# A change to a kernel

A Trainium2 kernel in raw Bass. Each change is traced through the code before it is run; then its result is given, and at the end why.

## The inputs

From the reference program:

~~~python
kernel_name = 'mk_vit_tower_d1_tok_img256_r4_ecae91'
~~~

The reference program's inputs, by name, type and shape:

~~~text
x: float32 [32, 64, 64, 1]
L0_tok_p_w: float32 [3, 32]
L0_tok_p_b: float32 [32]
L0_tok_fw1: float32 [4, 32, 32, 12, 12, 2]
L0_tok_fw2: float32 [4, 32, 32, 12, 12, 2]
L0_tok_w_w: float32 [4, 32, 32]
L0_tok_w_b: float32 [4, 32]
L0_tok_bn_g: float32 [4, 32]
L0_tok_bn_b: float32 [4, 32]
L0_tok_q_w: float32 [32, 1]
L0_tok_q_b: float32 [1]
L0_attn_W_qkv: float32 [192, 64]
L0_attn_b_qkv: float32 [192]
L0_attn_kln_w: float32 [16, 1, 4]
L0_attn_kln_b: float32 [16, 1, 4]
L0_attn_vln_w: float32 [16, 1, 4]
L0_attn_vln_b: float32 [16, 1, 4]
L0_attn_W_proj: float32 [64, 64]
L0_attn_b_proj: float32 [64]
L0_ffn_Wr: float32 [64, 64]
L0_ffn_br: float32 [64]
L0_ffn_W1: float32 [64, 64, 128]
L0_ffn_b1: float32 [64, 128]
L0_ffn_W2: float32 [64, 128, 64]
L0_ffn_b2: float32 [64, 64]
~~~

## The kernel

This version passes the check below. Parts that the changes do not touch are left out, as marked.

~~~python
import concourse.bass as bass
from concourse import mybir
from contextlib import ExitStack
import numpy as np
B, S, CH, LAYERS = 32, 64, 32, 4
QG, JN = 4, 8
KX, KY = 24, 12
KG = KX // QG
GM = KG * KY * 2
NPIX = S * S
CW = 512
NC = NPIX // CW
YF = KY * 2
XB = 4
MK = 6
MSTEPS = KG * KY // MK
EPS = 1e-5
EXPERTS, TOKENS = 64, B * S
SLOT_TILES = 2 * TOKENS // 128 + EXPERTS
PCOLS = 128 + 3
def constants():
    f = np.float64
# ... lines 23 to 53 left out
    grid = np.stack([np.repeat(lin, S), np.tile(lin, S), np.ones(NPIX, np.float32)])
    mask = np.kron(np.eye(16), np.ones((4, 4))) / S
    iota = np.tile(np.arange(64), (128, 1))
# ... lines 57 to 62 left out
def vit_tower(nc, x, lift_w, fw1, fw2, w_w, scales, q_w, q_b, W_qkv, b_qkv, kln_w, kln_b, vln_w, vln_b,
              W_proj, b_proj, Wr, br, wexp, b2, c_tri, c_pid, c_fy, c_fx, c_tx, c_ty, c_ident, c_avg, c_grid, c_mask, c_iota,
              c_f1, c_f2, c_gs,
              slots_x, slots_y, pixels_out, spectra_x, spectra_y, out):
    fp32 = mybir.dt.float32
    ALU = mybir.AluOpType
    ACT = mybir.ActivationFunctionType
    ctx = ExitStack()
    with ctx:
        def sb(name, shape, dt=fp32):
            return ctx.enter_context(nc.sbuf_tensor(name, shape, dt))
        def sem(name):
            return ctx.enter_context(nc.semaphore(name))
        big = sb("big", [128, JN, NPIX])
        modes = sb("modes", [128, B * GM])
        wmode = sb("wmode", [128, CH, GM])
        work = sb("work", [128, 8896])
        xmode = modes[:, :].rearrange("p (b f) -> p b f", b=B)
        z1t = modes[0:96, 0:2048].rearrange("p (s n) -> p s n", s=4)
        vch = work[:, 0:2048].rearrange("p (s n) -> p s n", s=4)
        vt = work[:, 2048:4096].rearrange("p (s n) -> p s n", s=4)
        cy_ = work[:, 4096:5632]
        dx_ = work[:, 5632:7168]
        xj = work[:, 8320:8896]
        xrow = work[0:4, 0:4608]
        xin = work[:, 4608:5632].rearrange("p (n y) -> p n y", n=B // 2)
        xk = work[0:64, 5632:7168]
        xs_ = work[0:96, 7168:7360].rearrange("p (m f) -> p m f", m=8)
        gsum = work[:, 7360:7504]
        f1, f2 = work[:, 7504:7600], work[0:64, 7600:7648].rearrange("p (a f) -> p a f", a=2)
        gspec = work[0:12, 7648:7792]
        typix = modes[0:103, 2048:4096].rearrange("p (s n) -> p s n", s=2)
        z1mix = modes[0:103, 0:2048].rearrange("p (s n) -> p s n", s=4)
        ymode = work[:, 0:4608].rearrange("p (b f) -> p b f", b=B)
        wring = work[:, 4608:7680].rearrange("p (s m c) -> p s m c", s=2, c=128)
        xslot = work[:, 7680:8896].rearrange("p (s n) -> p s n", s=2)
        xring = xslot[:, :, 32:].rearrange("p s (m t b) -> p s m t b", m=MK, t=3)
        z1 = work[:, 4608:6144]
        yq = work[:, 6144:6720]
        stats = work[:, 8064:8448].rearrange("p (n s) -> p n s", s=6)
        yp = work[:, 7488:8064]
        yt = work[0:96, 6720:7488]
        wflat = wmode[:, :, :].rearrange("p o f -> p (o f)")
        flat = big[:, :, :].rearrange("p j n -> p (j n)")
        pos = [0]
        def tail(n, rows=128):
            pos[0] += n
            return flat[0:rows, pos[0] - n:pos[0]]
        TT = 16
        res = tail(1024)
        xn, xc, sq = tail(1024), tail(2048), tail(2048)
        red, red2, red3 = tail(512), tail(512), tail(512)
        kv = tail(2048)
        xt, rt = tail(2048, 65), tail(2048, 65)
        qt, kvm, ct = tail(2048, 64), tail(2048, 64), tail(2048, 64)
        gl, lg, comb = tail(1024), tail(1024), tail(1024)
        mx, ixf, gate = tail(128), tail(128), tail(64)
        acc = tail(1024)
        first, second, chosen = tail(1024), tail(1024), tail(1024)
        before = tail(17 * 64)
        pos_ = xc[:, 0:1024]
        ntile, base = tail(64), tail(64)
        run = [tail(128), tail(128)]
        slotf, texf = tail(32), tail(1)
        ones_m = tail(128)
        xg = wflat[:, 3072:4096].rearrange("p (s n) -> p s n", s=4)
        xgt = tail(1024).rearrange("p (s n) -> p s n", s=2)
        hid = tail(1024).rearrange("p (s n) -> p s n", s=2)
        yg = tail(512).rearrange("p (s n) -> p s n", s=2)
        ysel = [gl, lg]
        assert pos[0] <= JN * NPIX
        wpos = [0]
        def tailw(n, rows):
            wpos[0] += n
            return modes[0:rows, wpos[0] - n:wpos[0]]
        wqkv, wproj, wroute = tailw(192, 65), tailw(64, 65), tailw(64, 65)
        b2all, mask, iota, lnwb = tailw(64, 64), tailw(64, 64), tailw(64, 128), tailw(256, 128)
        tri, pid = tailw(128, 128), tailw(1, 128)
        wt = wflat[:, 0:3072].rearrange("p (s k n) -> p s k n", s=4, k=4)
        qscaled = sb("qscaled", [128, 32])
        shift = work[:, 8192:8320]
        proj = work[:, 0:8192].rearrange("p (j h n) -> p j h n", j=JN, h=2)
        ixs = sb("ixs", [128, 128], mybir.dt.uint32)
        slot = sb("slot", [128, 32], mybir.dt.uint32)
        texp = sb("texp", [1, 128], mybir.dt.int32)
        fy, fx = sb("fy", [128, 48]), sb("fx", [128, 48])
        tx, ty = sb("tx", [96, 256]), sb("ty", [96, 256])
        ident, avg = sb("ident", [128, 128]), sb("avg", [128, 128])
        liftx = work[0:4, 7792:7920]
        liftg = work[0:12, 7920:8048]
        liftt = sb("liftt", [128, 7])
        lmix = sb("lmix", [7, 128])
        params = sb("params", [128, LAYERS, PCOLS])
        cur = sb("cur", [128, PCOLS])
        bn = sb("bn", [128, 16])
        qcol = sb("qcol", [128, 32])
        qb = sb("qb", [128, 1])
        qbias = sb("qbias", [128, 1])
        banks = [ctx.enter_context(nc.psum_tensor(f"bank{i}", [128, 512], fp32)) for i in range(8)]
        PA, PB, PC, PD = banks[0:2], banks[2:4], banks[4:6], banks[6:8]
        consts_in = sem("consts_in")
        zeroed = sem("zeroed")
        a_full, b_full, c_full, d_full = sem("a_full"), sem("b_full"), sem("c_full"), sem("d_full")
        a_free, b_free, c_free, d_free = sem("a_free"), sem("b_free"), sem("c_free"), sem("d_free")
        first_in, rows_in, pix_in = sem("first_in"), sem("rows_in"), [sem("pix_in0"), sem("pix_in1")]
        xs_ready, lmix_ready = sem("xs_ready"), sem("lmix_ready")
        v_ready, v_copied = sem("v_ready"), sem("v_copied")
        v_free = sem("v_free")
        x_sent, x_in = sem("x_sent"), sem("x_in")
        y_sent = sem("y_sent")
        pads_clear = sem("pads_clear")
        w_in, w_used = sem("w_in"), sem("w_used")
        cur_ready = sem("cur_ready")
        ring_clear = sem("ring_clear")
        exp_dve, exp_act = sem("exp_dve"), sem("exp_act")
        y_done = sem("y_done")
        yq_in, yp_ready = sem("yq_in"), sem("yp_ready")
        stat_done = sem("stat_done")
        bn_chain, bn_mm, bn_sq, bn_done = sem("bn_chain"), sem("bn_mm"), sem("bn_sq"), sem("bn_done")
        pool_past, dve_past, pe_past = sem("pool_past"), sem("dve_past"), sem("pe_past")
        out_sent, q_prep = sem("out_sent"), sem("q_prep")
        tail_in, ones_set, tail_chain = sem("tail_in"), sem("ones_set"), sem("tail_chain")
        pixels_sent, res_in, xn_ready, xt_full, xt_ready = sem("pixels_sent"), sem("res_in"), sem("xn_ready"), sem("xt_full"), sem("xt_ready")
        var_ready, std_ready = sem("var_ready"), sem("std_ready")
        kv_full, q_full, qt_ready, kv_taken, kv_ready = (sem("kv_full"), sem("q_full"), sem("qt_ready"),
                                                         sem("kv_taken"), sem("kv_ready"))
        kvm_full, kvm_ready, att_full, rt_ready = sem("kvm_full"), sem("kvm_ready"), sem("att_full"), sem("rt_ready")
        proj_full, gelu_ready, lg_full, lg_taken = sem("proj_full"), sem("gelu_ready"), sem("lg_full"), sem("lg_taken")
        dif_ready, exp_ready, comb_ready = sem("dif_ready"), sem("exp_ready"), sem("comb_ready")
        ct_full, ct_ready, bias_full, acc_ready = sem("ct_full"), sem("ct_ready"), sem("bias_full"), sem("acc_ready")
        slots_zeroed, chosen_ready, tot_full = sem("slots_zeroed"), sem("chosen_ready"), sem("tot_full")
        texf_ready, texr_full, texp_ready, slot_ready = (sem("texf_ready"), sem("texr_full"), sem("texp_ready"),
                                                         sem("slot_ready"))
        scattered = sem("scattered")
        wt_in, xg_in = [sem(f"wt_in{s}") for s in range(4)], [sem(f"xg_in{s}") for s in range(4)]
        yg_out = [sem("yg_out0"), sem("yg_out1")]
        xg_turned, xgt_ready, hid_full, hid_ready = sem("xg_turned"), sem("xgt_ready"), sem("hid_full"), sem("hid_ready")
        yg_full, yg_ready = sem("yg_full"), sem("yg_ready")
        gathered, sum_ready = [sem("gathered0"), sem("gathered1")], sem("sum_ready")
        A0, B0, C0, D0 = 2, 2, 2, 14
        AM, AI, AF = MSTEPS, 32, 64
        BI, BF = 32, 64
        CI, CF = 48, 32
        DI, DF = 48, 16
        AL, BL, CL, DL = AM + AI + AF, BI + BF, CI + CF, DI + DF
        GROUPS = SLOT_TILES // 4
        NFIRST = 16 * (5 + 2 * QG)
        NCONST = 16 * (5 * QG + 6 + 1)
        XJ = 16 * QG
        block = ctx.enter_context(nc.Block())
        @block.sync
        def _(sp):
            sp.dma_start(f1, c_f1).then_inc(first_in, 16)
            for a in range(2):
                sp.dma_start(xin[a * 64:(a + 1) * 64], x.rearrange("(n a) x y o -> a x n (y o)", a=2)[a]).then_inc(first_in, 16)
            sp.dma_start(f2, c_f2.rearrange("(a y) f -> y a f", a=2)).then_inc(first_in, 16)
            sp.dma_start(gspec, c_gs).then_inc(first_in, 16)
            sp.wait_ge(zeroed, 5)
            for g in range(QG):
                r = slice(g * CH, (g + 1) * CH)
                sp.dma_start(liftx[g:g + 1, r], lift_w[0:1, :]).then_inc(first_in, 16)
                sp.dma_start(liftg[g * 3:g * 3 + 3, r], lift_w[1:4, :]).then_inc(first_in, 16)
            def load_weights(l):
                for g in range(QG):
                    fw = (fw1, fw2)[g // 2]
                    k0 = (g % 2) * GM
                    sp.dma_start(wmode[g * CH:(g + 1) * CH, :, :], fw[l, :, :, k0:k0 + GM]).then_inc(w_in, 16)
            def send_spectra(l):
                def send(j):
                    sp.wait_ge(d_free, D0 + l * DL + DI + j * 2 + 4)
                    sp.dma_start(spectra_x[bass.ds(j, 1)].rearrange("a p f -> (a p) f"), xj[:, :]).then_inc(x_sent, 16)
                def fetch(j):
                    sp.wait_ge(x_sent, (l * JN + j + 2) * 16)
                    src = spectra_x[bass.ds(j, 1)].rearrange("a (q c) f -> c (a q) f", q=QG)
                    for g in range(QG):
                        sp.dma_start(xmode[g * CH:(g + 1) * CH, :, :].rearrange("p (q j) f -> p j q f", q=QG)[:, j],
                                     src[:, :, g * GM:(g + 1) * GM]).then_inc(x_in, 16)
                with sp.Fori(0, JN) as j:
                    send(j)
                    fetch(j)
            def send_mixed(j):
                sp.dma_start(spectra_y[bass.ds(j, 1)].rearrange("a p q f -> (a p) q f"),
                             ymode.rearrange("p (q j) f -> p j q f", q=QG)[:, j]).then_inc(y_sent, 16)
            def fetch_mixed(l, j, sent=JN):
                sp.wait_ge(y_sent, (l * JN + sent) * 16)
                src = spectra_y[bass.ds(j, 1)].rearrange("a (g o) q f -> o (a q) g f", g=QG)
                for q in range(QG):
                    sp.dma_start(yq[q * CH:(q + 1) * CH, :].rearrange("p (g f) -> p g f", g=QG),
                                 src[:, q, :, :]).then_inc(yq_in, 16)
            xv = x.rearrange("(q j) (k r) y o -> j k q (r y o)", q=QG, k=4)
            gv = c_grid.rearrange("p (k n) -> k p n", k=4)
            def pixels(j, k):
                sp.dma_start(typix[96:100, k % 2, :], xv[j, k]).then_inc(pix_in[k % 2], 16)
                sp.dma_start(typix[100:103, k % 2, :], gv[k]).then_inc(pix_in[k % 2], 16)
# ... lines 257 to 265 left out
            for dst, src in ((fy, c_fy), (fx, c_fx), (tx, c_tx), (ty, c_ty), (ident, c_ident), (avg, c_avg)):
                sp.dma_start(dst[:, :], src).then_inc(consts_in, 16)
            sp.dma_start(qb[:, :], q_b.rearrange("(a c) -> a c", a=1).broadcast_to([128, 1])).then_inc(consts_in, 16)
            sp.wait_ge(xs_ready, 1)
# ... lines 270 to 279 left out
            def first_group(j, last):
                if not last:
                    sp.wait_ge(yp_ready, j + 1)
                    fetch_mixed(0, j + 1)
                for k in range(2):
                    sp.wait_ge(b_full, B0 + j * 4 + k + 1)
                    pixels(j, k + 2)
                if not last:
                    for k in range(2):
                        sp.wait_ge(b_full, B0 + j * 4 + k + 3)
                        pixels(j + 1, k)
# ... lines 291 to 293 left out
            def rest_of_layer(l):
                sp.wait_ge(a_free, A0 + l * AL + AM + 2)
                send_mixed(0)
                fetch_mixed(l, 0, 1)
                with sp.Fori(1, JN) as j:
                    send_mixed(j)
                with sp.Fori(0, JN - 1) as j:
                    sp.wait_ge(yp_ready, l * JN + j + 1)
                    fetch_mixed(l, j + 1)
            def next_layer(l):
                sp.wait_ge(w_used, l + 1)
                load_weights(l + 1)
                send_spectra(l)
# ... lines 307 to 312 left out
            for dst, src in ((wqkv[0:64, :], W_qkv), (wqkv[64:65, :], b_qkv.rearrange("(a n) -> a n", a=1)),
                             (wproj[0:64, :], W_proj), (wproj[64:65, :], b_proj.rearrange("(a n) -> a n", a=1)),
                             (wroute[0:64, :], Wr), (wroute[64:65, :], br.rearrange("(a n) -> a n", a=1)),
                             (b2all, b2), (mask, c_mask), (iota, c_iota), (tri, c_tri), (pid, c_pid)):
                sp.dma_start(dst, src).then_inc(tail_in, 16)
            for n, src in enumerate((kln_w, vln_w, kln_b, vln_b)):
                sp.dma_start(lnwb[:, n * 64:(n + 1) * 64],
                             src.rearrange("h (a o) d -> a (h o d)", a=1).broadcast_to([128, 64])).then_inc(tail_in, 16)
            sp.wait_ge(b_free, B0 + LAYERS * BL - BF + JN * 2 + 2)
            pv = pixels_out.rearrange("(q j) (h r n) -> r q j h n", q=QG, h=2, r=4)
# ... lines 323 to 329 left out
            def experts(i, s):
                return nc.values_load_multi_w_load_instructions(texp[0:1, bass.ds(i * 16 + s * 4, 8)],
                                                                engines=(mybir.EngineType.SP,), min_val=0,
                                                                max_val=EXPERTS - 1)[1]
            def weights(s, es):
                for k in range(4):
                    sp.dma_start(wt[:, s, k, :], wexp[bass.ds(es[k], 1), :, :].rearrange("e p n -> (e p) n")).then_inc(wt_in[s], 16)
# ... lines 337 to 352 left out
        def _(pool):
# ... lines 354 to 364 left out
            def clear_ring(l):
                pool.sem_inc(pool_past, 1)
                pool.memset(xslot[:, :, 0:32], 0.0).then_inc(pads_clear, 1)
                pool.wait_ge(pads_clear, l + 1)
                pool.sem_inc(pool_past, 1)
                pool.memset(work[:, 4608:7680], 0.0).then_inc(ring_clear, 1)
            pool.wait_ge(x_in, JN * XJ)
            clear_ring(0)
# ... lines 373 to 378 left out
            for n, (dst, value) in enumerate(fills):
                if n:
                    pool.wait_ge(ones_set, n)
                pool.memset(dst, value).then_inc(ones_set, 1)
            pool.wait_ge(slots_zeroed, 32)
            pool.wait_ge(slot_ready, 1)
            for k in range(2):
                for t in range(TT):
                    pool.indirect_dma_start(slots_x, bass.IndirectOffsetOnAxis(ap=slot[:, k * TT + t:k * TT + t + 1], axis=0),
                                            xn[:, t * 64:(t + 1) * 64], None).then_inc(scattered, 16)
            def send(i, s):
                pool.wait_ge(yg_ready, i * 2 + s + 3)
                pool.dma_start(slots_y[bass.ds((i * 2 + s) * 512, 512), :].rearrange("(k p) n -> p k n", k=4),
                               yg[:, s, :].rearrange("p (k n) -> p k n", k=4)).then_inc(yg_out[s], 16)
# ... lines 393 to 403 left out
        def _(act):
            act.wait_ge(consts_in, NCONST)
            def forward(l):
                def apply(j, c):
                    act.wait_ge(v_free, (l * JN + j) * NC + c + 1)
                    act.wait_ge(v_copied, (l * JN + j) * NC + c + 1)
                    act.activation(vch[:, c % 4, :], big[:, j, c * CW:(c + 1) * CW], ACT.Relu, bias=bn[:, 9:10],
                                   scale=bn[:, 8:9]).then_inc(v_ready, 1)
                def cy_out(j, c):
                    act.wait_ge(b_full, B0 + l * BL + BI + j * NC + c + 1)
                    act.activation(cy_.rearrange("p (f x) -> p f x", f=YF)[:, :, c * 8:(c + 1) * 8],
                                   PB[c % 2][:, 0:192].rearrange("p (x f) -> p f x", x=8), ACT.Copy).then_inc(b_free, 1)
                def x_out(j, h):
                    act.wait_ge(d_full, D0 + l * DL + DI + j * 2 + h + 1)
                    dst = xj.rearrange("p (k y r) -> p y k r", k=KX, y=KY)[:, h * 6:h * 6 + 6]
                    act.activation(dst, PD[h][:, 0:288].rearrange("p (y k r) -> p y k r", y=6, k=KX),
                                   ACT.Copy).then_inc(d_free, 1)
                def group(j, last):
                    for c in range(NC):
                        if c < NC - 3:
                            apply(j, c + 3)
                        elif not last:
                            apply(j + 1, c - (NC - 3))
                        if c == 0:
                            act.wait_ge(c_free, C0 + l * CL + CI + j * 4 + 2)
                        cy_out(j, c)
                    act.wait_ge(x_sent, (l * JN + j + 1) * 16)
                    x_out(j, 0)
                    x_out(j, 1)
# ... lines 433 to 437 left out
            def mixing(l):
                act.wait_ge(x_in, (l + 1) * JN * XJ)
                def xs(k, h):
                    act.wait_ge(a_full, A0 + l * AL + k * 2 + h - 1)
                    src = xmode[:, :, bass.ds(k * YF + h * 12, 12)].rearrange("p b (m r) -> p m r b", r=2)
                    act.activation(xring[:, h, :, 0, :], src[:, :, 1, :], ACT.Copy, scale=-1.0).then_inc(exp_act, 1)
                    act.activation(xring[:, h, :, 1, :], src[:, :, 0, :], ACT.Copy).then_inc(exp_act, 1)
                    act.activation(xring[:, h, :, 2, :], src[:, :, 1, :], ACT.Copy).then_inc(exp_act, 1)
                def y_out(k, h):
                    act.wait_ge(a_full, A0 + l * AL + k * 2 + h + 1)
                    dst = ymode[:, :, bass.ds(k * YF + h * 12, 12)].rearrange("p b m -> p m b")
                    act.activation(dst, PA[h][:, 32:416].rearrange("p (m b) -> p m b", b=B), ACT.Copy).then_inc(a_free, 1)
                xs(0, 0)
                with act.Fori(0, KG - 1) as k:
# ... lines 452 to 458 left out
            def inverse(l):
                def z1_out(j, p):
                    if p == 0:
                        act.wait_ge(d_full, D0 + l * DL + j * 6)
                    act.wait_ge(c_full, C0 + l * CL + j * 6 + p + 1)
                    dst = z1.rearrange("p (x f) -> p x f", f=YF)[:, :, p * 4:p * 4 + 4]
                    act.activation(dst, PC[p % 2][:, 0:256].rearrange("p (x f) -> p x f", f=4),
                                   ACT.Copy).then_inc(c_free, 1)
                def u_out(j, c):
                    full, free, P, base = ((a_full, a_free, PA, A0 + l * AL + AM), (b_full, b_free, PB, B0 + l * BL))[c % 2]
                    act.wait_ge(full, base + j * 4 + c // 2 + 1)
                    act.activation(big[:, j, c * CW:(c + 1) * CW], P[(c // 2) % 2][:, :], ACT.Identity,
                                   bias=cur[:, 128:129]).then_inc(free, 1)
                for p in range(6):
                    z1_out(0, p)
                def group(j, last):
                    for c in range(NC):
                        u_out(j, c)
                        if c >= 4 and c < 7 and not last:
                            z1_out(j + 1, 2 * (c - 4))
                            z1_out(j + 1, 2 * (c - 4) + 1)
                with act.Fori(0, JN - 1) as j:
                    group(j, False)
                group(JN - 1, True)
            def norm(l):
                act.wait_ge(bn_sq, 2 * l + 1)
                act.activation(bn[:, 5:6], bn[:, 4:5], ACT.Sqrt).then_inc(bn_sq, 1)
            with act.Fori(0, LAYERS - 1) as l:
                mixing(l)
                act.wait_ge(cur_ready, l + 1)
                act.wait_ge(slots_zeroed, 32)
                inverse(l)
                norm(l)
                act.wait_ge(bn_done, l + 1)
                forward(l)
            mixing(LAYERS - 1)
            act.wait_ge(cur_ready, LAYERS)
            inverse(LAYERS - 1)
            norm(LAYERS - 1)
            act.wait_ge(ring_clear, LAYERS + 1)
            b0 = B0 + LAYERS * BL - BF
            with act.Fori(0, JN) as j:
                for h in range(2):
                    act.wait_ge(v_free, j * NC + (LAYERS - 1) * JN * NC + h * 4 + 8)
                    act.activation(proj[:, j, h, :], PB[h][:, :], ACT.Identity, bias=qbias[:, 0:1]).then_inc(b_free, 1)
            def deviation(n, scale, bias):
                act.wait_ge(var_ready, n)
                act.activation(red3[:, 0:bias], red2[:, 0:bias], ACT.Sqrt, scale=scale).then_inc(std_ready, 1)
            def xt_out(n):
                for b in range(4):
                    act.wait_ge(xt_full, n * 4 + b + 1)
                    act.activation(xt[0:64, b * 512:(b + 1) * 512], (PB + PC)[b][0:64, :], ACT.Copy).then_inc(xt_ready, 1)
            deviation(1, 1.0, TT)
            xt_out(0)
            for b in range(4):
                act.wait_ge(q_full, b + 1)
                act.activation(qt[:, b * 512:(b + 1) * 512], (PC + PD)[b][0:64, :], ACT.Copy).then_inc(qt_ready, 1)
            deviation(2, 1.0 / 3, 512)
            for b in range(2):
                act.wait_ge(proj_full, b + 1)
                act.activation(gl[:, b * 512:(b + 1) * 512], PA[b][:, :], ACT.Gelu).then_inc(gelu_ready, 1)
            deviation(3, 1.0, TT)
            xt_out(1)
            act.wait_ge(dif_ready, 1)
            act.activation(gate[:, 16:32], gate[:, 0:16], ACT.Exp).then_inc(exp_ready, 1)
            def tokens(i, s):
                rows = slots_x[bass.ds((i * 4 + s) * 512, 512), :].rearrange("(k p) n -> p k n", k=4)
                act.dma_start(xg[:, s, :].rearrange("p (k n) -> p k n", k=4), rows).then_inc(xg_in[s], 16)
            def turned(i, s, last=False):
                act.wait_ge(xg_turned, i * 4 + s + 1)
                act.activation(xgt[0:64, s % 2, :], PA[s % 2][0:64, :], ACT.Copy).then_inc(xgt_ready, 1)
                if not last:
                    tokens(i + 1, s)
            def units(i, s):
                act.wait_ge(hid_full, i * 4 + s + 1)
                act.activation(hid[:, s % 2, :], PB[s % 2][:, :], ACT.Relu).then_inc(hid_ready, 1)
            def group(i, s, last, ahead=False):
                if s < 2 or not last:
                    act.wait_ge(hid_full, i * 4 + s + 1)
                    turned(i + (s + 2) // 4, (s + 2) % 4, last or (ahead and s >= 2))
                if s < 3 or not last:
                    act.wait_ge(yg_full, i * 4 + s + 1)
                    units(i + (s + 1) // 4, (s + 1) % 4)
            act.wait_ge(scattered, 32 * 16)
            for s in range(4):
                tokens(0, s)
            turned(0, 0)
            turned(0, 1)
            units(0, 0)
            with act.Fori(0, GROUPS // 4 - 2) as i:
                for s in range(4):
                    group(i, s, False)
# ... lines 551 to 555 left out
        def _(dve):
            for s, n in ((a_free, 2), (b_free, 2), (c_free, 2), (d_free, 2), (v_free, 4), (v_copied, 4),
                         (yg_ready, 2), (hid_ready, 1), (yg_full, 1)):
                dve.sem_inc(s, n)
            def forward(l):
                with dve.Fori(0, JN) as j:
                    for c in range(NC):
                        dve.wait_ge(a_full, A0 + l * AL + AM + AI + j * NC + c + 1)
                        dve.wait_ge(b_full, B0 + l * BL + BI + j * NC + c - 3)
                        dve.tensor_copy(vt[:, c % 4, :], PA[c % 2][:, :]).then_inc(a_free, 1)
                        dve.tensor_copy(big[:, j, c * CW:(c + 1) * CW], vch[:, c % 4, :]).then_inc(v_copied, 1)
                    dve.wait_ge(d_full, D0 + l * DL + DI + j * 2)
                    for n in range(4):
                        dve.wait_ge(c_full, C0 + l * CL + CI + j * 4 + n + 1)
                        dve.tensor_copy(dx_[:, n * 384:(n + 1) * 384], PC[n % 2][:, 0:384]).then_inc(c_free, 1)
            def mixing(l):
# ... lines 572 to 574 left out
                with dve.Fori(0, KG) as k:
                    for h in range(2):
                        dve.wait_ge(a_full, A0 + l * AL + k * 2 + h - 1)
                        for g in range(QG):
                            r = slice(g * CH, (g + 1) * CH)
                            src = wmode[r, :, bass.ds(k * YF + h * 12, 12)].rearrange("p o m -> p m o")
                            dve.tensor_copy(wring[r, h, :, r], src).then_inc(exp_dve, 1)
                dve.wait_ge(exp_dve, (l + 1) * MSTEPS * QG)
                dve.sem_inc(w_used, 1)
            def first_mix():
                dve.wait_ge(a_full, A0 + AM)
                dve.tensor_copy(z1mix[96:103].rearrange("p s (k n) -> p (s k) n", k=4),
                                lmix[:, :].unsqueeze(1).to_broadcast([7, 16, 128])).then_inc(lmix_ready, 1)
                dve.tensor_copy(typix[0:96].rearrange("p s (k n) -> p (s k) n", k=4),
                                ty[:, :].unsqueeze(1).to_broadcast([96, 8, 256])).then_inc(lmix_ready, 1)
            def inverse(l):
                def yt_out(j, n):
                    if n == 0:
                        dve.wait_ge(c_full, C0 + l * CL + j * 6)
                    dve.wait_ge(d_full, D0 + l * DL + j * 6 + n + 1)
                    dve.tensor_copy(yt[:, n * 384:(n + 1) * 384], PD[n][0:96, 0:384]).then_inc(d_free, 1)
                def z1t_out(j, s):
                    dve.wait_ge(d_full, D0 + l * DL + j * 6 + 2 + s + 1)
                    dve.tensor_copy(z1t[:, s, :], PD[s % 2][0:96, :]).then_inc(d_free, 1)
                def take(j, c):
                    free, base = ((a_free, A0 + l * AL + AM), (b_free, B0 + l * BL))[c % 2]
                    dve.wait_ge(free, base + j * 4 + c // 2 + 3)
                    dve.bn_stats(stats[:, bass.ds(j * NC + c, 1), :],
                                 big[:, j, c * CW:(c + 1) * CW]).then_inc(stat_done, 1)
                def regroup(j):
                    dve.wait_ge(yq_in, (l * JN + j + 1) * XJ)
                    dve.wait_ge(d_full, D0 + l * DL + j * 6 - 4)
                    dve.sem_inc(dve_past, 1)
                    dve.tensor_copy(yp.rearrange("p (y k f) -> p k y f", y=KY // 2, k=KX),
                                    yq.rearrange("p (k y f) -> p k y f", k=KX, y=KY // 2)).then_inc(yp_ready, 1)
# ... lines 610 to 612 left out
                def group(j, last):
# ... lines 614 to 624 left out
                    take(j, 3)
                    if not last:
                        yt_out(j + 1, 1)
                    for c in range(4, NC):
# ... lines 629 to 632 left out
            def norm(l):
                n = [0]
                def step(ins):
                    n[0] += 1
                    ins.then_inc(bn_chain, 1)
                    dve.wait_ge(bn_chain, l * 8 + n[0])
                dve.wait_ge(stat_done, (l + 1) * JN * NC)
                dve.sem_inc(dve_past, 1)
                dve.bn_aggr(bn[:, 0:2], stats[:, :, :]).then_inc(bn_mm, 1)
                dve.wait_ge(bn_mm, l * 4 + 2)
                step(dve.tensor_copy(bn[:, 2:3], PD[0][:, 0:1]))
                step(dve.tensor_tensor(bn[:, 3:4], bn[:, 0:1], bn[:, 2:3], ALU.subtract))
                step(dve.tensor_tensor(bn[:, 3:4], bn[:, 3:4], bn[:, 3:4], ALU.mult))
                dve.tensor_tensor(bn[:, 3:4], bn[:, 3:4], bn[:, 1:2], ALU.add).then_inc(bn_mm, 1)
                dve.wait_ge(bn_mm, l * 4 + 4)
                dve.tensor_scalar(bn[:, 4:5], PD[0][:, 1:2], EPS, None, ALU.add).then_inc(bn_sq, 1)
                dve.wait_ge(bn_sq, 2 * l + 2)
                step(dve.reciprocal(bn[:, 6:7], bn[:, 5:6]))
                step(dve.tensor_tensor(bn[:, 8:9], bn[:, 6:7], cur[:, 129:130], ALU.mult))
                step(dve.tensor_tensor(bn[:, 7:8], bn[:, 2:3], bn[:, 8:9], ALU.mult))
                step(dve.tensor_tensor(bn[:, 9:10], cur[:, 130:131], bn[:, 7:8], ALU.subtract))
                step(dve.tensor_copy(bn[:, 10:11], bn[:, 9:10]))
                dve.sem_inc(bn_done, 1)
            for n, (P, full, free, k) in enumerate(((PA, a_full, a_free, 0), (PA, a_full, a_free, 1),
                                                    (PB, b_full, b_free, 0), (PB, b_full, b_free, 1))):
                dve.wait_ge(full, k + 1)
                dst = xk.rearrange("p (f n a) -> p f n a", f=2 * KX, n=B // 2)[:, :, n * 4:(n + 1) * 4, :]
                dve.tensor_copy(dst, P[k][0:64, 0:384].rearrange("p (n f a) -> p f n a", n=4, f=2 * KX)).then_inc(free, 1)
            dve.wait_ge(c_full, 1)
            dve.tensor_copy(gsum, PC[0][:, 0:GM]).then_inc(c_free, 1)
            dve.wait_ge(c_full, 2)
            dve.tensor_copy(xs_, PC[1][0:96, 0:192].rearrange("p (m f) -> p m f", m=8)).then_inc(c_free, 1)
            dve.wait_ge(c_free, 4)
            dve.sem_inc(xs_ready, 1)
            for n in range(2 * KG):
                k, b = slice((n // 2) * YF, (n // 2 + 1) * YF), slice((n % 2) * 16, (n % 2 + 1) * 16)
                dve.wait_ge(d_full, n + 1)
                dve.tensor_tensor(xmode[:, b, k], PD[n % 2][:, 0:384].rearrange("p (b f) -> p b f", b=16),
                                  gsum[:, k].unsqueeze(1).to_broadcast([128, 16, YF]), ALU.add).then_inc(d_free, 1)
            dve.wait_ge(d_free, 14)
            dve.sem_inc(x_sent, 16)
            dve.sem_inc(x_in, JN * XJ)
            for n in range(2):
                dve.wait_ge(d_full, 13 + n)
                dve.tensor_copy(lmix[:, n * 64:(n + 1) * 64], PD[n][0:7, 0:64]).then_inc(d_free, 1)
            mixing(0)
            first_mix()
            inverse(0)
            norm(0)
            forward(0)
            with dve.Fori(1, LAYERS - 1) as l:
                mixing(l)
                inverse(l)
                norm(l)
                forward(l)
            mixing(LAYERS - 1)
            inverse(LAYERS - 1)
            norm(LAYERS - 1)
            dve.tensor_scalar(qscaled[:, :], qcol[:, :], bn[:, 8:9], None, ALU.mult).then_inc(q_prep, 1)
            dve.tensor_copy(shift[:, :], bn[:, 9:10].to_broadcast([128, 128])).then_inc(q_prep, 1)
            dve.wait_ge(q_prep, 3)
            dve.tensor_scalar(qbias[:, :], PD[0][:, 2:3], qb[:, 0:1], None, ALU.add).then_inc(ring_clear, 1)
            n = [0]
            def step(ins):
                n[0] += 1
                ins.then_inc(tail_chain, 1)
                dve.wait_ge(tail_chain, n[0])
            def spread(a, k):
                return a.unsqueeze(2).to_broadcast([a.shape[0], a.shape[1], k])
            def grouped(a, k):
                return a.rearrange("p (g k) -> p g k", k=k)
            def normalise(src, dst, groups, k, scale, add, turn):
                width = groups * k
                s, c, w = grouped(src, k), grouped(xc[:, 0:width], k), grouped(sq[:, 0:width], k)
                step(dve.tensor_reduce(red[:, 0:groups], s, mybir.AxisListType.X, ALU.add))
                step(dve.tensor_scalar(red[:, 0:groups], red[:, 0:groups], 1.0 / k, None, ALU.mult))
                step(dve.tensor_tensor(c, s, spread(red[:, 0:groups], k), ALU.subtract))
                step(dve.tensor_tensor(w, c, c, ALU.mult))
                step(dve.tensor_reduce(red2[:, 0:groups], w, mybir.AxisListType.X, ALU.add))
                if scale is not None:
                    step(dve.tensor_scalar(red2[:, 0:groups], red2[:, 0:groups], scale, EPS, ALU.mult, ALU.add))
                dve.sem_inc(var_ready, 1)
                dve.wait_ge(std_ready, turn)
                if scale is None:
                    step(dve.tensor_scalar(red3[:, 0:groups], red3[:, 0:groups], add, None, ALU.add))
                step(dve.reciprocal(red3[:, 0:groups], red3[:, 0:groups]))
                step(dve.tensor_tensor(grouped(dst, k), c, spread(red3[:, 0:groups], k), ALU.mult))
            dve.wait_ge(res_in, 64)
            normalise(res, xn, TT, 64, 1.0 / 64, 0.0, 1)
            dve.sem_inc(xn_ready, 1)
            for b in range(4):
                dve.wait_ge(kv_full, b + 1)
                step(dve.tensor_copy(kv[:, b * 512:(b + 1) * 512], (PA + PB)[b][:, :]))
            normalise(kv, kv, 512, 4, None, EPS, 2)
            dve.wait_ge(tail_in, 15 * 16)
            kv3 = kv.rearrange("p (t n) -> p t n", t=TT)
            for n0_, op in ((0, ALU.mult), (1, ALU.add)):
                wb = lnwb[:, n0_ * 128:(n0_ + 1) * 128].unsqueeze(1).to_broadcast([128, TT, 128])
                step(dve.tensor_tensor(kv3, kv3, wb, op))
            dve.sem_inc(kv_ready, 1)
            for q in range(QG):
                dve.wait_ge(kvm_full, q + 1)
                step(dve.tensor_tensor(grouped(kvm[:, q * 512:(q + 1) * 512], 64), grouped((PA + PB)[q][0:64, :], 64),
                                       mask.unsqueeze(1).to_broadcast([64, JN, 64]), ALU.mult))
            dve.sem_inc(kvm_ready, 1)
            for b in range(4):
                dve.wait_ge(att_full, b + 1)
                dve.tensor_tensor(rt[0:64, b * 512:(b + 1) * 512], (PC + PD)[b][0:64, :], xt[0:64, b * 512:(b + 1) * 512],
                                  ALU.add).then_inc(rt_ready, 1)
            step(dve.tensor_tensor(res, res, xn, ALU.add))
            dve.wait_ge(gelu_ready, 2)
            step(dve.tensor_tensor(res, res, gl, ALU.add))
            normalise(res, xn, TT, 64, 1.0 / 64, 0.0, 3)
            dve.sem_inc(xn_ready, 1)
            for b in range(2):
                dve.wait_ge(lg_full, b + 1)
                step(dve.tensor_copy(lg[:, b * 512:(b + 1) * 512], PA[b][:, :]))
            for t in range(TT):
                top = dve.max(mx[:, t * 8:t * 8 + 8], lg[:, t * 64:t * 64 + 64])
            step(top)
            for t in range(TT):
                top = dve.max_index(ixs[:, t * 8:t * 8 + 8], mx[:, t * 8:t * 8 + 8], lg[:, t * 64:t * 64 + 64])
            step(top)
            step(dve.tensor_copy(ixf, ixs[:, :]))
            m8, i8 = grouped(mx, 8), grouped(ixf, 8)
            it = iota.unsqueeze(1).to_broadcast([128, TT, 64])
            f3, s3, c3 = grouped(first, 64), grouped(second, 64), grouped(comb, 64)
            step(dve.tensor_tensor(f3, it, i8[:, :, 0:1].to_broadcast([128, TT, 64]), ALU.is_equal))
            step(dve.tensor_tensor(s3, it, i8[:, :, 1:2].to_broadcast([128, TT, 64]), ALU.is_equal))
            step(dve.tensor_tensor(chosen, first, second, ALU.add))
            dve.sem_inc(chosen_ready, 1)
            step(dve.tensor_tensor(gate[:, 0:16], m8[:, :, 1], m8[:, :, 0], ALU.subtract))
            dve.sem_inc(dif_ready, 1)
            dve.wait_ge(ones_set, 8)
            dve.wait_ge(tot_full, 1)
            for t in range(TT):
                step(dve.tensor_tensor(before[:, (t + 1) * 64:(t + 2) * 64], before[:, t * 64:(t + 1) * 64],
                                       PC[t // 8][:, (t % 8) * 64:(t % 8 + 1) * 64], ALU.add))
            step(dve.tensor_scalar(base, before[:, TT * 64:(TT + 1) * 64], 1.0 / 128, None, ALU.mult))
            step(dve.tensor_tensor(grouped(sq[:, 0:1024], 16), spread(base, 16),
                                   iota[:, 0:16].unsqueeze(1).to_broadcast([128, 64, 16]), ALU.is_gt))
            step(dve.tensor_reduce(ntile, grouped(sq[:, 0:1024], 16), mybir.AxisListType.X, ALU.add))
            step(dve.tensor_copy(run[0][:, 64:128], ntile))
            for k in range(6):
                a, b = run[k % 2], run[(k + 1) % 2]
                step(dve.tensor_tensor(b[:, 64:128], a[:, 64:128], a[:, 64 - 2 ** k:128 - 2 ** k], ALU.add))
            ends = run[0][:, 64:128]
            step(dve.tensor_scalar(sq[:, 0:64], ends, pid[:, 0:1], None, ALU.is_le))
            step(dve.tensor_reduce(texf, sq[:, 0:64], mybir.AxisListType.X, ALU.add))
            step(dve.tensor_scalar(texf, texf, float(EXPERTS - 1), None, ALU.min))
            dve.sem_inc(texf_ready, 1)
            step(dve.tensor_tensor(base, ends, ntile, ALU.subtract))
            step(dve.tensor_scalar(base, base, 128.0, None, ALU.mult))
            for b in range(2):
                step(dve.tensor_tensor(pos_[:, b * 512:(b + 1) * 512], PB[b][:, :], before[:, b * 512:(b + 1) * 512], ALU.add))
            dve.wait_ge(texr_full, 1)
            dve.tensor_copy(texp[0:1, :], PD[0][0:1, 0:128]).then_inc(texp_ready, 1)
            step(dve.tensor_tensor(grouped(pos_, 64), grouped(pos_, 64), base.unsqueeze(1).to_broadcast([128, TT, 64]), ALU.add))
            for n_, hot in enumerate((first, second)):
                step(dve.tensor_tensor(sq[:, 0:1024], pos_, hot, ALU.mult))
                step(dve.tensor_reduce(slotf[:, n_ * TT:(n_ + 1) * TT], grouped(sq[:, 0:1024], 64), mybir.AxisListType.X, ALU.add))
            dve.tensor_copy(slot[:, :], slotf).then_inc(slot_ready, 1)
            dve.wait_ge(exp_ready, 1)
            step(dve.tensor_scalar(gate[:, 32:48], gate[:, 16:32], 1.0, None, ALU.add))
            step(dve.reciprocal(gate[:, 48:64], gate[:, 32:48]))
            step(dve.tensor_tensor(gate[:, 32:48], gate[:, 16:32], gate[:, 48:64], ALU.mult))
            step(dve.tensor_tensor(f3, f3, spread(gate[:, 48:64], 64), ALU.mult))
            step(dve.tensor_tensor(s3, s3, spread(gate[:, 32:48], 64), ALU.mult))
            step(dve.tensor_tensor(comb, first, second, ALU.add))
            dve.sem_inc(comb_ready, 1)
            def outputs(i, s, wait=True):
                dve.wait_ge(yg_full, i * 4 + s + 2)
                if wait:
                    dve.wait_ge(yg_out[s % 2], i * 32 + (s // 2) * 16)
                dve.tensor_copy(yg[:, s % 2, :], PC[s % 2][:, 0:256]).then_inc(yg_ready, 1)
# ... lines 808 to 812 left out
            for b in range(4):
                dve.wait_ge(ct_full, b + 1)
                dve.tensor_copy(ct[:, b * 512:(b + 1) * 512], (PB + PC)[b][0:64, :]).then_inc(ct_ready, 1)
            for b in range(2):
                dve.wait_ge(bias_full, b + 1)
                s_ = slice(b * 512, (b + 1) * 512)
                step(dve.tensor_tensor(acc[:, s_], PD[b][:, :], res[:, s_], ALU.add))
            for b in range(2):
                s_ = slice(b * 512, (b + 1) * 512)
                dve.wait_ge(gathered[b], 16 * 16)
                for k, g0 in ((0, 48), (1, 32)):
                    y = grouped(ysel[k][:, s_], 64)
                    step(dve.tensor_tensor(y, y, spread(gate[:, g0 + b * 8:g0 + b * 8 + 8], 64), ALU.mult))
                    step(dve.tensor_tensor(acc[:, s_], acc[:, s_], ysel[k][:, s_], ALU.add))
                dve.sem_inc(sum_ready, 1)
        @block.tensor
        def _(pe):
# ... lines 830 to 854 left out
            def forward(l):
                fa, fb, fc, fd = A0 + l * AL + AM + AI, B0 + l * BL + BI, C0 + l * CL + CI, D0 + l * DL + DI
                def turn(j, c):
                    pe.wait_ge(v_ready, (l * JN + j) * NC + c + 1)
                    pe.wait_ge(a_free, fa + j * NC + c + 1)
                    for n in range(4):
                        last = pe.transpose(PA[c % 2][:, n * 128:(n + 1) * 128], vch[:, c % 4, n * 128:(n + 1) * 128],
                                            ident[:, :])
                    last.then_inc(a_full, 1)
                def rows(j, c):
                    pe.wait_ge(a_free, fa + j * NC + c + 3)
                    pe.wait_ge(b_free, fb + j * NC + c + 1)
                    for n in range(4):
                        last = pe.matmul(PB[c % 2][:, n * 48:(n + 1) * 48], vt[:, c % 4, n * 128:(n + 1) * 128], fy[:, :],
                                         start=True, stop=True)
                    last.then_inc(b_full, 1)
                    pe.wait_ge(a_full, fa + j * NC + c + 1)
                    pe.sem_inc(v_free, 1)
# ... lines 873 to 888 left out
                def group(j, last):
                    for c in range(NC):
                        rows(j, c)
                        if c < NC - 2:
                            turn(j, c + 2)
                        elif not last:
                            turn(j + 1, c - (NC - 2))
                    columns(j)
# ... lines 897 to 914 left out
            def inverse(l, first):
                dbase = D0 + l * DL
                def spectra(j, n):
                    if n == 0:
                        pe.wait_ge(yp_ready, l * JN + j + 1)
                    pe.wait_ge(d_free, dbase + j * 6 + n + 1)
                    for k in range(3):
                        last = pe.transpose(PD[n][0:96, k * 128:(k + 1) * 128], yp[:, (n * 3 + k) * 96:(n * 3 + k + 1) * 96], ident[:, :])
                    last.then_inc(d_full, 1)
                def columns(j, p):
                    pe.wait_ge(d_free, dbase + j * 6 + p // 3 + 3)
                    pe.wait_ge(c_free, C0 + l * CL + j * 6 + p + 1)
                    pe.matmul(PC[p % 2][:, 0:256], yt[:, p * 128:(p + 1) * 128], tx[:, :], start=True,
                              stop=True).then_inc(c_full, 1)
                def turn(j, s):
                    pe.wait_ge(c_free, C0 + l * CL + j * 6 + 8)
                    pe.wait_ge(d_free, dbase + j * 6 + 2 + s + 1)
                    for k in range(4):
                        g = s * 4 + k
                        last = pe.transpose(PD[s % 2][0:96, k * 128:(k + 1) * 128], z1[:, g * 96:(g + 1) * 96], ident[:, :])
                    last.then_inc(d_full, 1)
# ... lines 936 to 985 left out
            def norm(l):
                pe.wait_ge(bn_mm, l * 4 + 1)
                pe.matmul(PD[0][:, 0:1], avg[:, :], bn[:, 0:1], start=True, stop=True).then_inc(bn_mm, 1)
                pe.wait_ge(bn_mm, l * 4 + 3)
                pe.matmul(PD[0][:, 1:2], avg[:, :], bn[:, 3:4], start=True, stop=True).then_inc(bn_mm, 1)
# ... lines 991 to 1012 left out
            pe.wait_ge(b_free, B0 + LAYERS * BL - BF + JN * 2 + 2)
            def tokens_to_columns(src, banks_, full):
                for t in range(TT):
                    last = pe.transpose(banks_[t // 4][0:64, (t % 4) * 128:(t % 4 + 1) * 128], src[:, t * 64:(t + 1) * 64],
                                        ident[:, :])
                    if t % 4 == 3:
                        last.then_inc(full, 1)
            pe.wait_ge(xn_ready, 1)
            tokens_to_columns(xn, PB + PC, xt_full)
            pe.wait_ge(tail_in, 15 * 16)
            pe.wait_ge(ones_set, 2)
            pe.wait_ge(xt_ready, 4)
# ... lines 1025 to 1074 left out
            pe.matmul(PD[0][0:1, 0:128], texf[:, 0:1], ident[:, :], start=True, stop=True).then_inc(texr_full, 1)
            def turn(i, s):
                pe.wait_ge(xg_in[s], i * 16 + 16)
                pe.sem_inc(pe_past, 1)
                for k in range(4):
                    last = pe.transpose(PA[s % 2][0:64, k * 128:(k + 1) * 128], xg[:, s, k * 64:(k + 1) * 64], ident[:, :])
                last.then_inc(xg_turned, 1)
            def hidden(i, s):
                pe.wait_ge(wt_in[s], i * 64 + 64)
                pe.wait_ge(xgt_ready, i * 4 + s + 1)
                for k in range(4):
                    last = pe.matmul(PB[s % 2][:, k * 128:(k + 1) * 128], wt[:, s, k, 64:192],
                                     xgt[:, s % 2, k * 128:(k + 1) * 128], start=True, stop=True)
                last.then_inc(hid_full, 1)
            def outputs(i, s):
                pe.wait_ge(hid_ready, i * 4 + s + 2)
                pe.wait_ge(yg_ready, i * 4 + s + 1)
                for k in range(4):
                    last = pe.matmul(PC[s % 2][:, k * 64:(k + 1) * 64], hid[:, s % 2, k * 128:(k + 1) * 128],
                                     wt[:, s, k, 0:64], start=True, stop=True)
                last.then_inc(yg_full, 1)
            def group(i, s, last):
                if s < 2 or not last:
                    pe.wait_ge(xgt_ready, i * 4 + s + 1)
                    turn(i + (s + 2) // 4, (s + 2) % 4)
                if s < 3 or not last:
                    pe.wait_ge(hid_ready, i * 4 + s + 1)
                    hidden(i + (s + 1) // 4, (s + 1) % 4)
                outputs(i, s)
# ... lines 1104 to 1120 left out
_INS = ['x', 'L0_tok_p_w', 'L0_tok_p_b', 'L0_tok_fw1', 'L0_tok_fw2', 'L0_tok_w_w', 'L0_tok_w_b', 'L0_tok_bn_g',
# ... lines 1122 to 1124 left out
def kernel(**inputs):
# ... lines 1126 to 1130 left out
    def give(name, a):
        arrays[name] = a
        args.append(nc.dram_tensor(name, a.shape, _mybir.dt.from_np(a.dtype), kind="ExternalInput").ap())
# ... lines 1134 to 1158 left out
    for name in ("slots_x", "slots_y"):
        args.append(nc.dram_tensor(name, (SLOT_TILES * 128, 64), _mybir.dt.float32, kind="Internal").ap())
    args.append(nc.dram_tensor("pixels_out", (B, NPIX), _mybir.dt.float32, kind="Internal").ap())
    args.append(nc.dram_tensor("spectra_x", (JN, QG * CH, QG * GM), _mybir.dt.float32, kind="Internal").ap())
    args.append(nc.dram_tensor("spectra_y", (JN, QG * CH, QG, GM), _mybir.dt.float32, kind="Internal").ap())
    args.append(nc.dram_tensor("out_0", (B, S, S), _mybir.dt.float32, kind="ExternalOutput").ap())
# ... lines 1165 to 1168 left out
~~~

## The check

Each version is built for the chip and then run in the instruction-level simulator with its race detector on. The run must end, and the outputs must be finite and agree with the reference within bounds. A version can fail by a data race, a semaphore race, a deadlock, NaN or inf, wrong values, a read of memory that it has not written, or a refusal by the build. The simulator fills memory that was never written with NaN and refuses most reads of bytes that still belong to an earlier tile.

## Change 1, to the kernel above

~~~diff
--- before.py
+++ after.py
@@ -183,7 +183,7 @@
         out_sent, q_prep = sem("out_sent"), sem("q_prep")
         tail_in, ones_set, tail_chain = sem("tail_in"), sem("ones_set"), sem("tail_chain")
         pixels_sent, res_in, xn_ready, xt_full, xt_ready = sem("pixels_sent"), sem("res_in"), sem("xn_ready"), sem("xt_full"), sem("xt_ready")
-        var_ready, std_ready = sem("var_ready"), sem("std_ready")
+        var_ready, std_ready, sq_ready = sem("var_ready"), sem("std_ready"), sem("sq_ready")
         kv_full, q_full, qt_ready, kv_taken, kv_ready = (sem("kv_full"), sem("q_full"), sem("qt_ready"),
                                                          sem("kv_taken"), sem("kv_ready"))
         kvm_full, kvm_ready, att_full, rt_ready = sem("kvm_full"), sem("kvm_ready"), sem("att_full"), sem("rt_ready")
@@ -511,6 +511,9 @@
             deviation(1, 1.0, TT)
             xt_out(0)
             for b in range(4):
+                act.wait_ge(kv_taken, b + 1)
+                act.activation(sq[:, b * 512:(b + 1) * 512], xc[:, b * 512:(b + 1) * 512], ACT.Square).then_inc(sq_ready, 1)
+            for b in range(4):
                 act.wait_ge(q_full, b + 1)
                 act.activation(qt[:, b * 512:(b + 1) * 512], (PC + PD)[b][0:64, :], ACT.Copy).then_inc(qt_ready, 1)
             deviation(2, 1.0 / 3, 512)
@@ -701,30 +704,40 @@
                 return a.unsqueeze(2).to_broadcast([a.shape[0], a.shape[1], k])
             def grouped(a, k):
                 return a.rearrange("p (g k) -> p g k", k=k)
-            def normalise(src, dst, groups, k, scale, add, turn):
-                width = groups * k
-                s, c, w = grouped(src, k), grouped(xc[:, 0:width], k), grouped(sq[:, 0:width], k)
-                step(dve.tensor_reduce(red[:, 0:groups], s, mybir.AxisListType.X, ALU.add))
-                step(dve.tensor_scalar(red[:, 0:groups], red[:, 0:groups], 1.0 / k, None, ALU.mult))
-                step(dve.tensor_tensor(c, s, spread(red[:, 0:groups], k), ALU.subtract))
+            def over_deviation(dst, groups, k):
+                step(dve.reciprocal(red3[:, 0:groups], red3[:, 0:groups]))
+                step(dve.tensor_tensor(grouped(dst, k), grouped(xc[:, 0:groups * k], k), spread(red3[:, 0:groups], k),
+                                       ALU.mult))
+            def normalise(src, dst, turn):
+                c, w = grouped(xc[:, 0:1024], 64), grouped(sq[:, 0:1024], 64)
+                step(dve.tensor_reduce(red[:, 0:TT], grouped(src, 64), mybir.AxisListType.X, ALU.add))
+                step(dve.tensor_scalar(red[:, 0:TT], red[:, 0:TT], 1.0 / 64, None, ALU.mult))
+                step(dve.tensor_tensor(c, grouped(src, 64), spread(red[:, 0:TT], 64), ALU.subtract))
                 step(dve.tensor_tensor(w, c, c, ALU.mult))
-                step(dve.tensor_reduce(red2[:, 0:groups], w, mybir.AxisListType.X, ALU.add))
-                if scale is not None:
-                    step(dve.tensor_scalar(red2[:, 0:groups], red2[:, 0:groups], scale, EPS, ALU.mult, ALU.add))
+                step(dve.tensor_reduce(red2[:, 0:TT], w, mybir.AxisListType.X, ALU.add))
+                step(dve.tensor_scalar(red2[:, 0:TT], red2[:, 0:TT], 1.0 / 64, EPS, ALU.mult, ALU.add))
                 dve.sem_inc(var_ready, 1)
                 dve.wait_ge(std_ready, turn)
-                if scale is None:
-                    step(dve.tensor_scalar(red3[:, 0:groups], red3[:, 0:groups], add, None, ALU.add))
-                step(dve.reciprocal(red3[:, 0:groups], red3[:, 0:groups]))
-                step(dve.tensor_tensor(grouped(dst, k), c, spread(red3[:, 0:groups], k), ALU.mult))
+                over_deviation(dst, TT, 64)
+            dve.wait_ge(tail_in, 15 * 16)
+            w4 = grouped(wqkv[:, 64:192], 4)
+            step(dve.tensor_reduce(red[0:65, 0:32], w4, mybir.AxisListType.X, ALU.add))
+            step(dve.tensor_scalar(red[0:65, 0:32], red[0:65, 0:32], 0.25, None, ALU.mult))
+            step(dve.tensor_tensor(w4, w4, spread(red[0:65, 0:32], 4), ALU.subtract))
             dve.wait_ge(res_in, 64)
-            normalise(res, xn, TT, 64, 1.0 / 64, 0.0, 1)
+            normalise(res, xn, 1)
             dve.sem_inc(xn_ready, 1)
             for b in range(4):
                 dve.wait_ge(kv_full, b + 1)
-                step(dve.tensor_copy(kv[:, b * 512:(b + 1) * 512], (PA + PB)[b][:, :]))
-            normalise(kv, kv, 512, 4, None, EPS, 2)
-            dve.wait_ge(tail_in, 15 * 16)
+                dve.tensor_copy(xc[:, b * 512:(b + 1) * 512], (PA + PB)[b][:, :]).then_inc(kv_taken, 1)
+            for b in range(4):
+                dve.wait_ge(sq_ready, b + 1)
+                step(dve.tensor_reduce(red2[:, b * 128:(b + 1) * 128], grouped(sq[:, b * 512:(b + 1) * 512], 4),
+                                       mybir.AxisListType.X, ALU.add))
+            dve.sem_inc(var_ready, 1)
+            dve.wait_ge(std_ready, 2)
+            step(dve.tensor_scalar(red3[:, 0:512], red3[:, 0:512], EPS, None, ALU.add))
+            over_deviation(kv, 512, 4)
             kv3 = kv.rearrange("p (t n) -> p t n", t=TT)
             for n0_, op in ((0, ALU.mult), (1, ALU.add)):
                 wb = lnwb[:, n0_ * 128:(n0_ + 1) * 128].unsqueeze(1).to_broadcast([128, TT, 128])
@@ -742,7 +755,7 @@
             step(dve.tensor_tensor(res, res, xn, ALU.add))
             dve.wait_ge(gelu_ready, 2)
             step(dve.tensor_tensor(res, res, gl, ALU.add))
-            normalise(res, xn, TT, 64, 1.0 / 64, 0.0, 3)
+            normalise(res, xn, 3)
             dve.sem_inc(xn_ready, 1)
             for b in range(2):
                 dve.wait_ge(lg_full, b + 1)
~~~

### Trace

1. The hunks, in order.
   - Semaphores: `sq_ready` is new, beside `var_ready` and `std_ready`.
   - ACT, after `xt_out(0)`: four waits on `kv_taken`, each followed by a `Square` from `xc[:, b*512:(b+1)*512]` to the same columns of `sq`, incrementing `sq_ready`.
   - DVE helpers: `normalise` is narrowed to 16 groups of 64, and `over_deviation` holds its last two operations.
   - DVE, new block before `dve.wait_ge(res_in, 64)`: the `tail_in` wait moves up; `red[0:65, 0:32]` is written, and `wqkv[:, 64:192]` is centred in place.
   - DVE, kv part: PSUM copies go to `xc` instead of `kv` and increment `kv_taken`. Four reduces write quarters of `red2`. The old mean and subtraction are gone.
   - The third `normalise` call loses its extra arguments.

2. Algebra of the centring. `wqkv` has 65 rows, the last being the bias. Each output k/v column is the sum over rows of token times weight. Subtracting the mean of four neighbouring columns in every row, bias included, gives outputs whose group mean is zero. `grouped(wqkv[:, 64:192], 4)` has 32 groups, matching `red[0:65, 0:32]`. The kv tensor has 16 tiles of 128 columns, hence 512 groups of 4. The arithmetic agrees, provided the kv matmul uses columns 64 to 191; that line is left out.

3. Does PE read centred weights? The three new DVE operations use `step`, which waits on `tail_chain` after each. Then come `normalise(res, xn, 1)` and `dve.sem_inc(xn_ready, 1)`. PE has `pe.wait_ge(xn_ready, 1)`, then the transposes, then `pe.wait_ge(xt_ready, 4)` before the projections. The weights are therefore finished first. The in-place subtraction reads and writes the same element, and its operands all start at partition 0. It closes.

4. The kv pipeline, trip by trip. At b = 0 DVE waits `kv_full` 1, copies PA[0] to `xc[:, 0:512]`, and `kv_taken` becomes 1; ACT squares into `sq[:, 0:512]`, and `sq_ready` becomes 1. At b = 2 the source is PB[0], columns 1024 to 1535, with counts of 3. At b = 3 the counts are 4 and the columns end at 2048, the width of `xc` and `sq`. DVE issues all four copies before its first `sq_ready` wait, so ACT is fed. Each reduce of 512 columns in groups of 4 gives 128 sums, and `red2` is filled to 512.

5. Old contents of `xc` and `sq`: the first `normalise` ended with stepped reads of `xc`, and its use of `sq` was also stepped before `xn_ready`. ACT's first square follows `kv_taken` 1, which follows all of that. The final `over_deviation(kv, 512, 4)` reads `xc` after `std_ready` 2, behind ACT's squares on the same engine and behind `sq_ready` 4 in DVE. It closes.

6. Variance value: `deviation(2, 1.0 / 3, 512)` takes the square root of the sum over 3; DVE then adds EPS, takes the reciprocal and multiplies. That is the earlier sequence. `var_ready` still gets one increment per turn.

7. Could the new ACT waits make a cycle? ACT waits `kv_taken`, DVE waits `kv_full`, and PE needs `xt_ready` 4, which ACT posted in `xt_out(0)` just before. No printed wait closes a loop. `kv_taken` had no printed increment before, so the four DVE increments meet the thresholds 1 to 4.

8. The moved block. Which bytes is `red`? `tail` hands out columns of `flat`, which is `big`. `res` is 0 to 1023, `xn` 1024 to 2047, `xc` 2048 to 4095, `sq` 4096 to 6143, so `red` starts at 6144. With NPIX = 4096, `red[0:65, 0:32]` is `big[0:65, 1, 2048:2080]`: group j = 1, chunk c = 4 of the last layer's field.

9. Who still needs these bytes? `inverse(LAYERS - 1)` writes them through `u_out`. There is no `forward` after the last layer. ACT makes `proj[:, j, h, :]` from `PB[h]`, waiting on `v_free`, for j from 0 to 7. `qscaled` is formed from `bn[:, 8:9]`, so PE's projection starts only after the last `norm`, and the field it projects is held in `big`. The PE lines themselves are left out, but `big` is the only printed holder of that field.

10. What held back the first tail write before? `dve.wait_ge(res_in, 64)` preceded the first `red` write. SP's pixel stores stand behind `sp.wait_ge(b_free, B0 + LAYERS * BL - BF + JN * 2 + 2)`, meaning every projection bank was evacuated, and `res` comes from those pixels. So `res_in` ordered the write after all projection reads.

11. What holds it now? DVE passes `dve.wait_ge(q_prep, 3)`, issues the `qbias` operation and waits only `tail_in` at 15 * 16 = 240. SP issues the 11 + 4 loads before that `b_free` wait. ACT cannot even begin evacuating until `ring_clear` reaches LAYERS + 1, which that `qbias` operation supplies. So at this point DVE runs beside the projection.

12. Does `tail_in` order it some other way? The loads target `modes`, free after the last inverse. The lines just before them are left out; only a wait there for the projection's end could help, and the printed `b_free` wait after the loads would then be redundant. On the printed lines, nothing orders DVE's reduce into `red` with PE's read of `big[:, 1, 2048:2560]`. The architecture page of the Trainium skill says engines run in parallel and synchronize only through semaphores.

13. Can timing make it harmless? PE must walk pixel chunks in order, and PB's two banks are recycled by ACT, while 15 small loads issued early may already be complete. The write can come before, during or after the read. If it comes earlier, 32 pixels of one group get weight means instead of field values; either way the pair is unordered.

14. Weighing. The square pipeline, the centring algebra and the counts hold. The fault is the use of `red` as scratch before `res_in`, while the storage it aliases is still the field being projected. It occurs before any of the new kv work. The forecast is a data race between DVE's write to `red` and PE's projection reads of `big`, with wrong values as a consequence rather than the first report.

Verdict before the run: it fails with a data race (chance of passing: 12 in 100).

### Result

The version failed with a data race.

~~~text
RaceCondition: Single-core race (core 0)
WRITE(big) without proper synchronization with prior op READ(big) which is PE instruction #4357, but this WRITE is only synchronized with PE instructions through #4344.
Prior Instruction I-6275 :  PE Matmult wait:S[b_free]>=326 out=[dt.float32@bank3_set:[[512, 32], [1, 512]]] in=[dt.float32@big_set+6144:[[32768, 128], [1, 512]], dt.float32@qscaled_set:[[32, 128], [1, 32]]] start_tensor_calc=True stop_tensor_calc=True tile_size=(128, 32) tile_position=(0, 0)  update:S[v_free]++1
Current Instruction I-3841 : DVE TensorReduce wait:S[tail_in]>=240 out=[dt.float32@big_set+6144:[[32768, 65], [1, 32]]] in=[dt.float32@modes_set+64:[[4608, 65], [4, 32], [1, 4]]] op=AluOpType.add axis=AxisListType.X  update:S[tail_chain]++1
~~~

## Trying a fix

Step 10, with steps 8 and 11, found this. I-3841 is DVE's first `red` reduce, waiting `tail_in` 240 and writing `big` from 6144; I-6275 is PE's matmul #4357 reading those columns. DVE is ordered only through #4344, so the centring must wait for `res_in`.

~~~diff
--- before.py
+++ after.py
@@ -721,9 +721,9 @@
                 over_deviation(dst, TT, 64)
             dve.wait_ge(tail_in, 15 * 16)
+            dve.wait_ge(res_in, 64)
             w4 = grouped(wqkv[:, 64:192], 4)
             step(dve.tensor_reduce(red[0:65, 0:32], w4, mybir.AxisListType.X, ALU.add))
             step(dve.tensor_scalar(red[0:65, 0:32], red[0:65, 0:32], 0.25, None, ALU.mult))
             step(dve.tensor_tensor(w4, w4, spread(red[0:65, 0:32], 4), ALU.subtract))
-            dve.wait_ge(res_in, 64)
             normalise(res, xn, 1)
             dve.sem_inc(xn_ready, 1)
~~~

`res_in` follows the pixel stores, which follow the evacuation of every projection bank, so all writes to `red` again come after PE's reads of `big`. The centring still ends before `xn_ready`, which PE awaits before the k/v products. No count or byte range changes, and SP needs nothing from the moved operations. The remaining risk is a fault hidden later, in the new `Square` hand-off or in the left-out k/v matmul's columns; both look sound. Chance of passing: 88 in 100.

The patched version passed the check.

The pass confirms that this order satisfies the detector and the values; the patched version was not run on a chip. It cures the fault but gives up the centring's early place beside the projection. "The centring must wait for `res_in`" is too strong: only its use of `red` needs that order, and scratch outside `big`, such as `work[0:65, 8320:8352]` past `shift`, which looks free on the printed lines, would be another remedy. The forecast's path from the pixel stores to `res_in` and its k/v products rest on left-out lines.

## Why change 1 failed

Semaphores, directly or through a chain of waits, must order a write after another engine's earlier read of the same bytes, whatever names the two use; the architecture page of the Trainium skill gives the basis, engines synchronising only through semaphores. Before the change, `dve.wait_ge(res_in, 64)` stood ahead of the first `red` write. A chip could compute wrong values: if DVE wrote first, PE would project weight means as pixels; that was not run.

The trace in hindsight. The forecast was right. Step 8 decided it, and steps 10 and 11 found the lost wait. The message settles step 9's left-out PE lines (the projection does read `big`) and step 12's doubt about an unseen wait (nothing ordered the pair). Step 2's use of columns 64 to 191 by the kv matmul rested on a left-out line; the patched version's pass supports it. Step 13's timing of the loads was a guess.

To carry over. When a block is moved ahead of a wait, work out which storage its scratch names alias and whether the skipped wait was what kept an earlier reader or writer on another engine away from those bytes.
